# A change to a kernel

A Trainium2 kernel in Tile for eight cores. Each change is traced through the code before it is run; then its result is given, and at the end why.

## The inputs

From the reference program:

~~~python
kernel_name = 'mk_decoder_postln_d1_seqx_r4_e786a2'
~~~

The reference program's inputs, by name, type and shape, before any split over the cores:

~~~text
x: bfloat16 [16, 256, 256]
ctx_1024: bfloat16 [16, 256, 256]
L0_attn_qkv_w: bfloat16 [768, 256]
L0_attn_qkv_b: bfloat16 [768]
L0_attn_proj_w: bfloat16 [256, 256]
L0_attn_proj_b: bfloat16 [256]
L0_xattn_Wq: bfloat16 [256, 256]
L0_xattn_bq: bfloat16 [256]
L0_xattn_Wk: bfloat16 [256, 256]
L0_xattn_bk: bfloat16 [256]
L0_xattn_Wv: bfloat16 [256, 256]
L0_xattn_bv: bfloat16 [256]
L0_ffn_gate_w: bfloat16 [16, 256]
L0_ffn_w_gate_up: bfloat16 [16, 256, 256]
L0_ffn_w_down: bfloat16 [16, 128, 256]
L0_ffn_shared_w_gate: bfloat16 [704, 256]
L0_ffn_shared_w_up: bfloat16 [704, 256]
L0_ffn_shared_w_down: bfloat16 [256, 704]
L0_ffn_shared_gate_w: bfloat16 [1, 256]
~~~

## The kernel

This version passes the check below.

~~~python
import numpy as np
import ml_dtypes
import concourse.bass as bass
import concourse.tile as tile
from concourse import mybir
dt = mybir.dt
AF = mybir.ActivationFunctionType
ALU = mybir.AluOpType
AX = mybir.AxisListType
F32, BF, F16, F32R = dt.float32, dt.bfloat16, dt.float16, dt.float32r
EPS = 1e-5
def input_shard_spec():
    return {"ctx_1024": (("core_a", "core_b", "hbm"), None, None)}
def _tables():
    d = np.arange(128) % 16
    inv = 1.0 / 10000.0 ** (np.arange(0, 16, 2) / 16.0)
    ang = np.arange(256)[None, :] * inv[d % 8][:, None]
    cs = np.stack([np.cos(ang), np.sin(ang)], 1).astype(np.float32)
    perm = np.zeros((96, 192), np.float32)
    for i in range(64):
        perm[i, i] = 1.0
    for blk in range(4):
        for j in range(16):
            dst = 64 + blk * 16 + j
            if j < 8:
                perm[blk * 16 + j + 8, dst] = -1.0
            else:
                perm[blk * 16 + j - 8, dst] = 1.0
    for h in range(2):
        for rep in range(2):
            for j in range(16):
                perm[64 + 16 * h + j, 128 + 32 * h + 16 * rep + j] = 1.0
    return cs, perm
def kernel(tc, ins, outs):
    nc = tc.nc
    out = outs[0]
    cs_np, perm_np = _tables()
    bfn = ml_dtypes.bfloat16
    cs_d = nc.inline_tensor(cs_np, name="k_cs")
    perm_d = nc.inline_tensor(perm_np.astype(bfn), name="k_perm")
    idb_d = nc.inline_tensor(np.eye(128).astype(bfn), name="k_idb")
    idf_d = nc.inline_tensor(np.eye(128).astype(np.float32), name="k_idf")
    idh_d = nc.inline_tensor(np.eye(128).astype(np.float16), name="k_idh")
    negm = np.zeros((128, 1), np.float32)
    negm[np.arange(128) % 32 >= 16] = -1.0
    ng_d = nc.inline_tensor(negm, name="k_negm")
    selm = np.zeros((128, 4, 128), np.float32)
    for p in range(128):
        o = 64 * (p % 32 // 16) + p % 16
        if p % 64 < 32:
            selm[p, 0, o] = selm[p, 0, o + 32] = selm[p, 1, o + 16] = 1.0
        else:
            selm[p, 2, o] = selm[p, 2, o + 16] = selm[p, 3, o + 32] = 1.0
    sel_d = nc.inline_tensor(selm.astype(bfn), name="k_sel")
    onem = np.zeros((128, 1), np.float32)
    onem[[48, 112]] = 1.0
    one_d = nc.inline_tensor(onem, name="k_one")
    io_d = nc.inline_tensor(np.tile(np.arange(16, dtype=np.float32), (128, 1)), name="k_iota")
    V, S, G, T, SP = nc.vector, nc.scalar, nc.gpsimd, nc.tensor, nc.sync
    xf = ins["x"][:, :, :].rearrange("b n d -> (b n) d")
    cf = ins["ctx_1024"][:, :, :].rearrange("b n d -> (b n) d")
    qkvw, qkvb = ins["L0_attn_qkv_w"], ins["L0_attn_qkv_b"]
    from contextlib import ExitStack
    es = ExitStack()
    with es:
        cp = es.enter_context(tc.sbuf_pool(name="const", bufs=1))
        wk = es.enter_context(tc.sbuf_pool(name="work", bufs=2))
        def T1(shape, d, name):
            return cp.tile(shape, d, name=name)
        def W(shape, d, tag, bufs=None):
            return wk.tile(shape, d, tag=tag, name=tag, **({"bufs": bufs} if bufs else {}))
        pid = SP.partition_id()
        S.preload_act_table_set("natural_log_exp_and_others")
        wn = T1([96, 256], BF, "wn")
        bn = T1([96, 1], BF, "bn")
        for i in range(3):
            SP.dma_start(out=wn[32 * i:32 * i + 32, :], in_=qkvw[bass.ds(pid * 32 + 256 * i, 32), :])
        idb = T1([128, 128], BF, "idb")
        S.dma_start(out=idb[:], in_=idb_d[:, :])
        perm = T1([96, 192], BF, "perm")
        S.dma_start(out=perm[:], in_=perm_d[:, :])
        xs = [cp.tile([128, 16, 256], BF, tag=f"bigA{i}", name=f"xs{i}") for i in range(2)]
        xv = xf.rearrange("(n p) d -> p n d", p=128)
        for q in (0, 2, 1, 3, 4, 6, 5, 7):
            eng = S if q in (0, 1) else SP
            eng.dma_start(out=xs[q // 4][:, 4 * (q % 4):4 * (q % 4) + 4, :], in_=xv[:, 4 * q:4 * q + 4, :])
            if q == 2:
                bview = qkvb[:].rearrange("(n o) -> n o", o=1)
                for i in range(3):
                    SP.dma_start(out=bn[32 * i:32 * i + 32, :], in_=bview[bass.ds(pid * 32 + 256 * i, 32), :])
                cst = T1([128, 2, 256], F32, "cst")
                SP.dma_start(out=cst[:], in_=cs_d[:, :, :])
        QK = [T1([128, 2, 512], BF, f"QK{i}") for i in range(8)]
        sel = T1([128, 4, 128], BF, "sel")
        S.dma_start(out=sel[:], in_=sel_d[:, :, :])
        sel1 = T1([128, 1], F32, "sel1")
        S.dma_start(out=sel1[:], in_=one_d[:, :])
        ones = T1([128, 32], F16, "ones")
        G.memset(ones[:], 1.0)
        halfm = T1([128, 2], F32, "halfm")
        G.memset(halfm[:], -0.5)
        neg1 = T1([128, 1], F32, "neg1")
        G.memset(neg1[:], -1.0)
        xT = [cp.tile([128, 2, 2048], BF, tag=f"bigB{i}", name=f"xT{i}") for i in range(2)]
        VH = [T1([128, 4, 2, 32], F16, f"VH{i}") for i in range(8)]
        VL = [T1([128, 4, 2, 32], F16, f"VL{i}") for i in range(8)]
        wT = T1([128, 2, 192], BF, "wT")
        bA = T1([128, 2], F32, "bA")
        bvb = T1([128, 64], F32, "bvb")
        pools = []
        def P(shape, d, tag="mm", bufs=2):
            return pools[-1].tile(shape, d, tag=tag, name=tag, bufs=bufs)
        ps_ctx = tc.psum_pool(name="pq", bufs=1)
        pools.append(ps_ctx.__enter__())
        wz = T1([128, 512], BF, "wz")
        V.memset(wz[:], 0.0)
        def keep_warm(ps, n=1, w=512):
            for _ in range(n):
                T.matmul(ps, lhsT=wz[:, 0:128], rhs=wz[:, 0:w], start=True, stop=True)
        keep_warm(P([128, 512], F32, "v", 1)[:], 11)
        for c in range(2):
            ps = P([128, 192], F32)
            T.matmul(ps[:], lhsT=wn[:, 128 * c:128 * c + 128], rhs=perm[:], start=True, stop=True)
            V.tensor_copy(out=wT[:, c, :], in_=ps[:])
        def biases():
            ps = P([128, 128], F32)
            for k in range(2):
                T.matmul(ps[0:64, k:k + 1], lhsT=perm[:, 64 * k:64 * k + 64], rhs=bn[:], start=True, stop=True)
            for k in range(2):
                T.matmul(ps[64:128, k:k + 1], lhsT=perm[:, 64 * k:64 * k + 64], rhs=bn[:], start=True, stop=True)
            bnr = T1([96, 128], BF, "bnr")
            V.tensor_copy(out=bnr[:], in_=bn[:].to_broadcast([96, 128]))
            T.matmul(ps[:, 64:128], lhsT=bnr[:], rhs=perm[:, 128:192], start=True, stop=True)
            V.tensor_copy(out=bA[:], in_=ps[:, 0:2])
            V.tensor_copy(out=bvb[:], in_=ps[:, 64:128])
        csb = [cst[:, k, :].unsqueeze(1).to_broadcast([128, 2, 256]) for k in range(2)]
        HLs = {}
        def qA(i):
            bb, g = i // 2, i % 2
            for ab in range(2):
                ch = g + 2 * ab
                ps = P([128, 4, 2, 128], BF)
                for n in range(4):
                    for c in range(2):
                        T.transpose(ps[:, n, c, :], xs[bb][:, 4 * ch + n, 128 * c:128 * c + 128], idb[:])
                dst = xT[bb][:, :, 512 * ch:512 * ch + 512].rearrange("p c (n k) -> p n c k", n=4)
                if ab:
                    V.tensor_copy(out=dst, in_=ps[:])
                else:
                    S.copy(out=dst, in_=ps[:])
        def qB(i):
            bb, g = i // 2, i % 2
            if i == 0:
                biases()
            pAB = [P([128, 512], F32, "ab", 2) for _ in range(2)]
            for k in range(2):
                for c in range(2):
                    for ab in range(2):
                        tok = 512 * (g + 2 * ab)
                        T.matmul(pAB[k][64 * ab:64 * ab + 64, :], lhsT=wT[:, c, 64 * k:64 * k + 64], rhs=xT[bb][:, c, tok:tok + 512], start=c == 0, stop=c == 1)
            t1 = W([128, 512], F32, "t1")
            t2 = W([128, 512], F32, "t2")
            for k, t in ((0, t1), (1, t2)):
                V.scalar_tensor_tensor(out=t[:].rearrange("p (a b) -> p a b", a=2), in0=pAB[k][:].rearrange("p (a b) -> p a b", a=2), scalar=bA[:, k:k + 1], in1=csb[k], op0=ALU.add, op1=ALU.mult)
            R = W([128, 512], F32, "R")
            G.tensor_tensor(out=R[:], in0=t1[:], in1=t2[:], op=ALU.add)
            HL = W([128, 2, 512], BF, "HL")
            HLs[i] = (HL, R)
        def qH(i):
            HL, R = HLs[i]
            S.copy(out=HL[:, 0, :], in_=R[:])
        def qL(i):
            HL, R = HLs[i]
            V.tensor_tensor(out=HL[:, 1, :], in0=R[:], in1=HL[:, 0, :], op=ALU.subtract)
        def qC(i):
            bb, g = i // 2, i % 2
            HL = HLs[i][0]
            for qi in range(2):
                sB = [P([128, 512], F32, "sel", 3) for _ in range(2)]
                for w in range(2):
                    for ab in range(2):
                        T.matmul(sB[ab][:], lhsT=sel[64 * ab:64 * ab + 64, 2 * qi + w, :], rhs=HL[64 * ab:64 * ab + 64, w, :], start=w == 0, stop=w == 1)
                for ab in range(2):
                    qk = QK[4 * bb + g + 2 * ab]
                    if qi == 0:
                        S.copy(out=qk[:, 0, :], in_=sB[ab][:])
                    else:
                        S.activation(out=qk[:, 1, :], in_=sB[ab][:], func=AF.Identity, bias=sel1[:, 0:1])
        def qD(i):
            bb, g = i // 2, i % 2
            for ab in range(2):
                ch = g + 2 * ab
                ps = P([128, 4, 64], F32, "v", 1)
                for n in range(4):
                    for c in range(2):
                        T.matmul(ps[:, n, :], lhsT=xT[bb][:, c, 512 * ch + 128 * n:512 * ch + 128 * n + 128], rhs=wT[:, c, 128:192], start=c == 0, stop=c == 1)
                vf = W([128, 4, 64], F32, "vf")
                V.tensor_tensor(out=vf[:], in0=ps[:], in1=bvb[:].unsqueeze(1).to_broadcast([128, 4, 64]), op=ALU.add)
                vh, vl = VH[4 * bb + ch], VL[4 * bb + ch]
                G.tensor_copy(out=vh[:].rearrange("p n h d -> p n (h d)"), in_=vf[:])
                G.tensor_tensor(out=vl[:].rearrange("p n h d -> p n (h d)"), in0=vf[:], in1=vh[:].rearrange("p n h d -> p n (h d)"), op=ALU.subtract)
        YN = [T1([128, 4, 256], F16, f"YN{i}") for i in range(2)]
        nms, prd = {}, {}
        def a1(p, k):
            bb, bp = p // 4, p % 4
            if k == 0:
                nms[p] = W([128, 2, 2, 2], BF, "nm", 4)
            nm = nms[p]
            b = bp + 4 * k
            qk = QK[4 * bb + b // 2]
            o = 256 * (b % 2)
            s1 = [P([128, 2, 256], F32, "s1", 3) for _ in range(2)]
            keep_warm(s1[0][:].rearrange("p a b -> p (a b)"))
            for qt in range(2):
                for h in range(2):
                    T.matmul(s1[h][:, qt, :], lhsT=qk[64 * h:64 * h + 48, 0, o + 128 * qt:o + 128 * qt + 128], rhs=qk[64 * h:64 * h + 48, 1, o:o + 256], start=True, stop=True)
            for h in range(2):
                V.tensor_reduce(out=nm[:, :, k, h], in_=s1[h][:], axis=AX.X, op=ALU.max, negate=True)
        def a1m(p):
            bb, bp = p // 4, p % 4
            nm = nms[p]
            pm = P([4, 2, 128], BF, "s1", 3)
            for qt in range(2):
                T.transpose(pm[:, qt, :], nm[:, qt, :, :].rearrange("p k h -> p (k h)"), idb[:])
            mT = W([4, 256], BF, "mT", 4)
            V.tensor_copy(out=mT[:], in_=pm[:].rearrange("p q c -> p (q c)"))
            for k in range(2):
                b = bp + 4 * k
                qk = QK[4 * bb + b // 2]
                o = 256 * (b % 2)
                SP.dma_start(out=qk[:].rearrange("(h s) q c -> s h q c", h=2)[48, :, 0, o:o + 256], in_=mT[2 * k:2 * k + 2, :])
        def a2(p, k):
            bb, bp = p // 4, p % 4
            if k == 0:
                prd[p] = []
            b = bp + 4 * k
            qk = QK[4 * bb + b // 2]
            o = 256 * (b % 2)
            s2 = [P([128, 2, 256], F32, "s2", 2) for _ in range(2)]
            for kt in range(2):
                for h in range(2):
                    T.matmul(s2[h][:, kt, :], lhsT=qk[64 * h:64 * h + 49, 1, o + 128 * kt:o + 128 * kt + 128], rhs=qk[64 * h:64 * h + 49, 0, o:o + 256], start=True, stop=True)
            for h in range(2):
                pr = W([128, 2, 256], F16, "pr", 8)
                S.activation(out=pr[:], in_=s2[h][:], func=AF.Exp, scale=0.25)
                prd[p].append(pr)
        pvs = {}
        def a3(p):
            bb, bp = p // 4, p % 4
            oS = P([128, 2, 256], F32, "oS", 1)
            for j, kt in ((0, 0), (1, 0), (0, 1), (1, 1), (2, 0), (2, 1)):
                for gq in range(4):
                    k, h = gq // 2, gq % 2
                    b = bp + 4 * k
                    n = 2 * (b % 2) + kt
                    wts = (VH[4 * bb + b // 2][:, n, h, :], VL[4 * bb + b // 2][:, n, h, :], ones[:])[j]
                    T.matmul(oS[32 * gq:32 * gq + 32, j // 2, :], lhsT=wts, rhs=prd[p][gq][:, kt, :], start=kt == 0 and j != 1, stop=kt == 1 and j >= 1)
            oc = W([128, 2, 256], F32, "oc")
            S.copy(out=oc[:], in_=oS[:])
            rv = W([128, 256], F32, "rv")
            S.activation(out=rv[:], in_=oc[:, 1, :], func=AF.Ln)
            S.activation(out=rv[:], in_=rv[:], func=AF.Exp, scale=-1.0)
            yf = W([128, 256], F32, "yf")
            G.tensor_tensor(out=yf[:], in0=oc[:, 0, :], in1=rv[:], op=ALU.mult)
            yh = W([128, 256], F16, "yh")
            G.tensor_copy(out=yh[:], in_=yf[:])
            pvs[p] = (yh, yf)
        def a4(p):
            yh, yf = pvs[p]
            V.scalar_tensor_tensor(out=YN[p // 4][:, p % 4, :], in0=yh[:], scalar=negm[:, 0:1], in1=yf[:], op0=ALU.mult, op1=ALU.add)
        negm = T1([128, 1], F32, "negm")
        S.dma_start(out=negm[:], in_=ng_d[:, :])
        ET = mybir.EngineType
        ENG = {ET.PE, ET.DVE, ET.Activation, ET.Pool}
        region = tc.manual_schedule(engines=ENG)
        region.__enter__()
        qA(0)
        qB(0)
        qH(0)
        for i in range(4):
            if i < 3:
                qA(i + 1)
            qL(i)
            qC(i)
            if i < 3:
                qB(i + 1)
            qD(i)
            if i < 3:
                qH(i + 1)
        ps_ctx.__exit__(None, None, None)
        att_pool = tc.psum_pool(name="pa", bufs=1, reuse_waits="tile")
        pools.append(att_pool.__enter__())
        wnat = cp.tile([128, 16, 256], BF, tag="bigA1", name="wnat")
        nat = []
        def natural(key, name):
            t = wnat[:, 2 * len(nat):2 * len(nat) + 2, :]
            nat.append(t)
            SP.dma_start(out=t, in_=ins[key][:, :].rearrange("(n p) d -> p n d", p=128))
            return t
        wpn = natural("L0_attn_proj_w", "wpn")
        wqn = natural("L0_xattn_Wq", "wqn")
        wkn = natural("L0_xattn_Wk", "wkn")
        wvn = natural("L0_xattn_Wv", "wvn")
        cx = wnat[:, 8:12, :]
        SP.dma_start(out=cx, in_=cf.rearrange("(n p) d -> p n d", p=128))
        idf = T1([128, 128], F32, "idf")
        SP.dma_start(out=idf[:], in_=idf_d[:, :])
        idh = T1([128, 128], F16, "idh")
        SP.dma_start(out=idh[:], in_=idh_d[:, :])
        iot = T1([128, 16], F32, "iot")
        SP.dma_start(out=iot[:], in_=io_d[:, :])
        xl = T1([128, 4, 256], BF, "xl")
        SP.dma_start(out=xl[:], in_=xf[bass.ds(pid * 512, 512), :].rearrange("(t p) d -> p t d", p=128))
        pbb = T1([128, 256], BF, "pbb")
        SP.dma_start(out=pbb[:], in_=ins["L0_attn_proj_b"][:].rearrange("(o d) -> o d", o=1).to_broadcast([128, 256]))
        bvb2 = T1([128, 256], BF, "bvb2")
        SP.dma_start(out=bvb2[:], in_=ins["L0_xattn_bv"][:].rearrange("(o d) -> o d", o=1).to_broadcast([128, 256]))
        bqn = T1([128, 2, 1], BF, "bqn")
        with nc.allow_non_contiguous_dma(reason="tiny bias"):
            SP.dma_start(out=bqn[:], in_=ins["L0_xattn_bq"][:].rearrange("(c p o) -> p c o", p=128, o=1))
        gn = T1([17, 256], BF, "gn")
        SP.dma_start(out=gn[0:16, :], in_=ins["L0_ffn_gate_w"][:, :])
        SP.dma_start(out=gn[16:17, :], in_=ins["L0_ffn_shared_gate_w"][:, :])
        wgu = T1([128, 16, 2, 256], BF, "wgu")
        wd = T1([128, 16, 256], BF, "wd")
        sgu = cp.tile([128, 16, 256], BF, tag="bigA0", name="sgu")
        sgn, sun = sgu[:, 0:6, :], sgu[:, 6:12, :]
        for t, key in ((sgn, "L0_ffn_shared_w_gate"), (sun, "L0_ffn_shared_w_up")):
            SP.dma_start(out=t[:, 0:5, :], in_=ins[key][0:640, :].rearrange("(n p) d -> p n d", p=128))
            SP.dma_start(out=t[0:64, 5, :], in_=ins[key][640:704, :])
        sdn = T1([128, 2, 704], BF, "sdn")
        SP.dma_start(out=sdn[:], in_=ins["L0_ffn_shared_w_down"][:, :].rearrange("(n p) f -> p n f", p=128))
        for e in range(0, 16, 4):
            for c in range(2):
                SP.dma_start(out=wgu[:, e:e + 4, c, :], in_=ins["L0_ffn_w_gate_up"][e:e + 4, 128 * c:128 * c + 128, :].rearrange("e p f -> p e f"))
            SP.dma_start(out=wd[:, e:e + 4, :], in_=ins["L0_ffn_w_down"][e:e + 4, :, :].rearrange("e p f -> p e f"))
        wpJ = T1([128, 16, 256], F16, "wpJ")
        WvT = T1([128, 2, 256], BF, "WvT")
        Am = T1([128, 2, 256], F32R, "Am")
        ub = T1([128, 2], F32, "ub")
        cTb = T1([128, 2, 512], BF, "cTb")
        cTr = T1([128, 2, 512], F32R, "cTr")
        V2h = T1([128, 4, 256], BF, "V2h")
        V2l = T1([128, 4, 256], BF, "V2l")
        xpb = T1([128, 4, 256], F32, "xpb")
        gwT = T1([128, 2, 17], BF, "gwT")
        sgT = T1([128, 2, 704], BF, "sgT")
        suT = T1([128, 2, 704], BF, "suT")
        sdT = T1([128, 6, 256], BF, "sdT")
        def prep():
            WpT = T1([128, 2, 256], F16, "WpT")
            ps = P([128, 2, 2, 128], BF)
            for n in range(2):
                for c in range(2):
                    T.transpose(ps[:, c, n, :], wpn[:, n, 128 * c:128 * c + 128], idb[:])
            S.copy(out=WpT[:], in_=ps[:].rearrange("p c n k -> p c (n k)"))
            wp_d = nc.dram_tensor("wp_scratch", [256, 256], F16)
            SP.dma_start(out=wp_d[:, :].rearrange("(c p) e -> p c e", p=128), in_=WpT[:])
            for x in range(8):
                SP.dma_start(out=wpJ[16 * x:16 * x + 16, :, :], in_=wp_d[:, :].rearrange("(j d) e -> d j e", d=16))
            yield
            ps = P([128, 2, 2, 128], BF)
            for n in range(2):
                for c in range(2):
                    T.transpose(ps[:, c, n, :], wvn[:, n, 128 * c:128 * c + 128], idb[:])
            S.copy(out=WvT[:], in_=ps[:].rearrange("p c n k -> p c (n k)"))
            yield
            ps = P([128, 2, 256], F32)
            for c in range(2):
                for e in range(2):
                    T.matmul(ps[:, c, :], lhsT=wqn[:, e, 128 * c:128 * c + 128], rhs=wkn[:, e, :], start=e == 0, stop=e == 1)
            S.copy(out=Am[:], in_=ps[:])
            yield
            ps = P([128, 2], F32)
            for c in range(2):
                for e in range(2):
                    T.matmul(ps[:, c:c + 1], lhsT=wkn[:, e, 128 * c:128 * c + 128], rhs=bqn[:, e, :], start=e == 0, stop=e == 1)
            S.copy(out=ub[:], in_=ps[:])
            yield
            ps = P([128, 2, 4, 128], BF)
            for n in range(4):
                for c in range(2):
                    T.transpose(ps[:, c, n, :], cx[:, n, 128 * c:128 * c + 128], idb[:])
            S.copy(out=cTb[:], in_=ps[:].rearrange("p c n k -> p c (n k)"))
            G.tensor_copy(out=cTr[:], in_=cTb[:])
            for n in range(4):
                yield
                ps = P([128, 256], F32)
                for c in range(2):
                    T.matmul(ps[:], lhsT=cTb[:, c, 128 * n:128 * n + 128], rhs=WvT[:, c, :], start=c == 0, stop=c == 1)
                vf2 = W([128, 256], F32, "vf2", 1)
                V.tensor_tensor(out=vf2[:], in0=ps[:], in1=bvb2[:], op=ALU.add)
                G.tensor_copy(out=V2h[:, n, :], in_=vf2[:])
                G.tensor_tensor(out=V2l[:, n, :], in0=vf2[:], in1=V2h[:, n, :], op=ALU.subtract)
            for t in range(4):
                G.tensor_tensor(out=xpb[:, t, :], in0=xl[:, t, :], in1=pbb[:], op=ALU.add)
            yield
            ps = P([128, 2, 18], BF)
            for c in range(2):
                T.transpose(ps[:, c, 0:17], gn[:, 128 * c:128 * c + 128], idb[0:17, 0:17])
            S.copy(out=gwT[:], in_=ps[:, :, 0:17])
            for dst, src in ((sgT, sgn), (suT, sun)):
                for c in range(2):
                    yield
                    ps = P([128, 768], BF)
                    for n in range(6):
                        r = 128 if n < 5 else 64
                        T.transpose(ps[:, 128 * n:128 * n + r], src[0:r, n, 128 * c:128 * c + 128], idb[0:r, 0:r])
                    S.copy(out=dst[:, c, :], in_=ps[:, 0:704])
            for hf in range(2):
                yield
                ps = P([128, 3, 2, 128], BF)
                for k in range(3):
                    n = 3 * hf + k
                    r = 128 if n < 5 else 64
                    for c in range(2):
                        T.transpose(ps[0:r, k, c, :], sdn[:, c, 128 * n:128 * n + r], idb[:])
                if hf == 0:
                    S.copy(out=sdT[:, 0:3, :], in_=ps[:].rearrange("p k c j -> p k (c j)"))
                else:
                    S.copy(out=sdT[:, 3:5, :], in_=ps[:, 0:2, :, :].rearrange("p k c j -> p k (c j)"))
                    S.copy(out=sdT[0:64, 5, :], in_=ps[0:64, 2, :, :].rearrange("p c j -> p (c j)"))
            yield
        x1 = [T1([128, 2, 256], F32, f"x1_{i}") for i in range(2)]
        x1T = [T1([128, 2, 256], F32R, f"x1T_{i}") for i in range(2)]
        qqT = [T1([128, 2, 256], F32R, f"qqT_{i}") for i in range(2)]
        x2 = [T1([128, 2, 256], F32, f"x2_{i}") for i in range(2)]
        x2h = [T1([128, 2, 256], BF, f"x2h_{i}") for i in range(2)]
        x2l = [T1([128, 2, 256], BF, f"x2l_{i}") for i in range(2)]
        comb = [T1([128, 2, 17], BF, f"comb_{i}") for i in range(2)]
        combT = [T1([17, 256], BF, f"combT_{i}") for i in range(2)]
        cbc = [None, None]
        cbs = [T1([128, 1, 256], BF, f"cbs_{i}") for i in range(2)]
        mine = [T1([128, 2, 256], BF, f"mine_{i}") for i in range(2)]
        def ln2(dst, src):
            mv = W([128, 2, 2], F32, "mv")
            for h in range(2):
                st = W([128, 6], F32, "st")
                V.bn_stats(out=st[:], in_=src[:, h, :])
                V.bn_aggr(out=mv[:, h, :], in_=st[:])
            ve = W([128, 2], F32, "ve")
            V.tensor_scalar(out=ve[:], in0=mv[:, :, 1], scalar1=EPS, scalar2=None, op0=ALU.add)
            rs = W([128, 2], F32, "rs")
            G.tensor_tensor(out=rs[:], in0=ve[:], in1=halfm[:], op=ALU.pow)
            for h in range(2):
                V.tensor_scalar(out=dst[:, h, :], in0=src[:, h, :], scalar1=mv[:, h, 0:1], scalar2=rs[:, h:h + 1], op0=ALU.subtract, op1=ALU.mult)
        def chain(bb):
            pj = [P([128, 256], F32) for _ in range(2)]
            for j in range(16):
                for k in range(2):
                    for h in range(2):
                        gq = 2 * k + h
                        T.matmul(pj[h][64 * k:64 * k + 64, :], lhsT=YN[bb][32 * gq:32 * gq + 32, :, j:256:16], rhs=wpJ[32 * gq:32 * gq + 32, j, :], start=j == 0, stop=j == 15)
            r1 = W([128, 2, 256], F32, "r1", 1)
            for h in range(2):
                V.tensor_tensor(out=r1[:, h, :], in0=pj[h][:], in1=xpb[:, 2 * h + bb, :], op=ALU.add)
            ln2(x1[bb], r1)
            yield
            ps = P([128, 2, 2, 128], F32)
            for h in range(2):
                for c in range(2):
                    T.transpose(ps[:, c, h, :], x1[bb][:, h, 128 * c:128 * c + 128], idf[:])
            S.copy(out=x1T[bb][:], in_=ps[:].rearrange("p c h k -> p c (h k)"))
            yield
            ps = P([128, 2, 256], F32)
            for c2 in range(2):
                for c in range(2):
                    T.matmul(ps[:, c2, :], lhsT=Am[:, c, 128 * c2:128 * c2 + 128], rhs=x1T[bb][:, c, :], start=c == 0, stop=c == 1)
            S.activation(out=qqT[bb][:, 0, :], in_=ps[:, 0, :], func=AF.Identity, bias=ub[:, 0:1])
            S.activation(out=qqT[bb][:, 1, :], in_=ps[:, 1, :], func=AF.Identity, bias=ub[:, 1:2])
            yield
            sc = P([128, 2, 256], F32)
            for h in range(2):
                for c in range(2):
                    T.matmul(sc[:, h, :], lhsT=qqT[bb][:, c, 128 * h:128 * h + 128], rhs=cTr[:, c, 256 * h:256 * h + 256], start=c == 0, stop=c == 1)
            mx = W([128, 2], F32, "mx")
            V.tensor_reduce(out=mx[:], in_=sc[:], axis=AX.X, op=ALU.max, negate=True)
            mx2 = W([128, 2], F32, "mx2")
            V.tensor_scalar(out=mx2[:], in0=mx[:], scalar1=0.0625, scalar2=None, op0=ALU.mult)
            ee = W([128, 2, 256], F16, "ee", 1)
            sm = W([128, 2], F32, "sm")
            for h in range(2):
                S.activation(out=ee[:, h, :], in_=sc[:, h, :], func=AF.Exp, bias=mx2[:, h:h + 1], scale=0.0625, accum_out=sm[:, h:h + 1])
            rsm = W([128, 2], F32, "rsm")
            V.reciprocal(out=rsm[:], in_=sm[:])
            yield
            ps = P([128, 2, 2, 128], F16)
            for h in range(2):
                for c in range(2):
                    T.transpose(ps[:, h, c, :], ee[:, h, 128 * c:128 * c + 128], idh[:])
            eT = W([128, 2, 2, 128], F16, "eT", 1)
            S.copy(out=eT[:], in_=ps[:])
            yield
            ps = P([128, 2, 256], F32)
            for h in range(2):
                for kt in range(2):
                    T.matmul(ps[:, h, :], lhsT=eT[:, h, kt, :], rhs=V2h[:, 2 * h + kt, :], start=kt == 0, stop=False)
                    T.matmul(ps[:, h, :], lhsT=eT[:, h, kt, :], rhs=V2l[:, 2 * h + kt, :], start=False, stop=kt == 1)
            r2 = W([128, 2, 256], F32, "r1", 1)
            for h in range(2):
                V.scalar_tensor_tensor(out=r2[:, h, :], in0=ps[:, h, :], scalar=rsm[:, h:h + 1], in1=x1[bb][:, h, :], op0=ALU.mult, op1=ALU.add)
            ln2(x2[bb], r2)
            yield
            ps = P([128, 2, 2, 128], F32)
            for h in range(2):
                for c in range(2):
                    T.transpose(ps[:, c, h, :], x2[bb][:, h, 128 * c:128 * c + 128], idf[:])
            pv = ps[:].rearrange("p c h k -> p c (h k)")
            S.copy(out=x2h[bb][:], in_=pv)
            V.tensor_tensor(out=x2l[bb][:], in0=pv, in1=x2h[bb][:], op=ALU.subtract)
            yield
            ps = P([128, 2, 17], F32)
            for h in range(2):
                k = 0
                for src in (x2h[bb], x2l[bb]):
                    for c in range(2):
                        T.matmul(ps[:, h, :], lhsT=src[:, c, 128 * h:128 * h + 128], rhs=gwT[:, c, :], start=k == 0, stop=k == 3)
                        k += 1
            lg = W([128, 2, 17], F32, "lg")
            V.tensor_copy(out=lg[:], in_=ps[:])
            yield
            m8 = W([128, 2, 8], F32, "m8")
            i8 = W([128, 2, 8], dt.uint32, "i8")
            for h in range(2):
                V.max_with_indices(out_max=m8[:, h, :], out_indices=i8[:, h, :], in_=lg[:, h, 0:16])
            fi = W([128, 2, 2], F32, "fi")
            V.tensor_copy(out=fi[:], in_=i8[:, :, 0:2])
            df = W([128, 2, 2], F32, "df")
            V.tensor_tensor(out=df[:, :, 0:1], in0=m8[:, :, 1:2], in1=m8[:, :, 0:1], op=ALU.subtract)
            V.tensor_scalar(out=df[:, :, 1:2], in0=lg[:, :, 16:17], scalar1=-1.0, scalar2=60.0, op0=ALU.mult, op1=ALU.min)
            yield
            ex = W([128, 2, 2], F32, "ex")
            S.activation(out=ex[:], in_=df[:], func=AF.Exp)
            e1 = W([128, 2, 2], F32, "e1")
            V.tensor_scalar(out=e1[:], in0=ex[:], scalar1=1.0, scalar2=None, op0=ALU.add)
            w1 = W([128, 2, 2], F32, "w1")
            V.reciprocal(out=w1[:], in_=e1[:])
            w2 = W([128, 2, 1], F32, "w2")
            V.tensor_tensor(out=w2[:], in0=w1[:, :, 0:1], in1=ex[:, :, 0:1], op=ALU.mult)
            ma = W([128, 2, 16], F32, "ma")
            mb = W([128, 2, 16], F32, "mb")
            for h in range(2):
                V.tensor_scalar(out=ma[:, h, :], in0=iot[:], scalar1=fi[:, h, 0:1], scalar2=w1[:, h, 0:1], op0=ALU.is_equal, op1=ALU.mult)
                V.tensor_scalar(out=mb[:, h, :], in0=iot[:], scalar1=fi[:, h, 1:2], scalar2=w2[:, h, :], op0=ALU.is_equal, op1=ALU.mult)
            V.tensor_tensor(out=comb[bb][:, :, 0:16], in0=ma[:], in1=mb[:], op=ALU.add)
            V.tensor_copy(out=comb[bb][:, :, 16:17], in_=w1[:, :, 1:2])
            yield
            pt = P([17, 2, 128], BF)
            for h in range(2):
                T.transpose(pt[:, h, :], comb[bb][:, h, :], idb[:])
            V.tensor_copy(out=combT[bb][:], in_=pt[:].rearrange("p h k -> p (h k)"))
            cd = nc.dram_tensor(f"comb_scratch{bb}", [17, 256], BF)
            SP.dma_start(out=cd[:, :], in_=combT[bb][:])
            cbc[bb] = cp.tile([128, 16, 256], BF, tag=f"bigB{bb}", name=f"cbc{bb}")
            SP.dma_start(out=cbs[bb][:], in_=cd[16:17, :].rearrange("(o e) t -> o e t", o=1).to_broadcast([128, 1, 256]))
            for e0 in (0, 8):
                SP.dma_start(out=cbc[bb][:, e0:e0 + 8, :], in_=cd[e0:e0 + 8, :].rearrange("(o e) t -> o e t", o=1).to_broadcast([128, 8, 256]))
        def adv(gen, n=1):
            for _ in range(n):
                if gen is not None:
                    next(gen, None)
        pg_ = prep()
        c0 = chain(0)
        a1(0, 0)
        a1(0, 1)
        a1m(0)
        a1(1, 0)
        a1(1, 1)
        a1m(1)
        for p in range(9):
            gen = pg_ if p < 5 else c0
            n = 2 if p < 4 else 1
            if p + 2 < 8:
                a1(p + 2, 0)
            adv(gen, n)
            if p < 8:
                a2(p, 0)
            if p == 4:
                adv(pg_, 99)
            adv(gen)
            if p + 2 < 8:
                a1(p + 2, 1)
            adv(gen)
            if p < 8:
                a2(p, 1)
            adv(gen)
            if p >= 1:
                a3(p - 1)
            if p + 2 < 8:
                a1m(p + 2)
            if p >= 1:
                a4(p - 1)
            adv(gen, n)
        adv(c0, 99)
        att_pool.__exit__(None, None, None)
        pools.append(es.enter_context(tc.psum_pool(name="pm", bufs=1, reuse_waits="tile")))
        c1 = chain(1)
        def moe(bb, gen, lag, heng):
            y = [P([128, 256], F32, f"y{h}", 1) for h in range(2)]
            blocks = [("s", n) for n in range(6)] + [("e", e) for e in range(16)]
            hs = {}
            def gu(bi):
                kind, i = blocks[bi]
                r = 64 if (kind, i) == ("s", 5) else 128
                pg = P([128, 2, 256], F32, "pg", 3)
                for q in range(2):
                    for c in range(2):
                        if kind == "s":
                            lw = (sgT, suT)[q][:, c, 128 * i:128 * i + r]
                        else:
                            lw = wgu[:, i, c, 128 * q:128 * q + 128]
                        T.matmul(pg[0:r, q, :], lhsT=lw, rhs=x2h[bb][:, c, :], start=c == 0, stop=c == 1)
                sg = W([128, 256], BF, "sg")
                S.activation(out=sg[0:r, :], in_=pg[0:r, 0, :], func=AF.Silu)
                h1 = W([128, 256], BF, "h1", 8)
                V.tensor_tensor(out=h1[0:r, :], in0=sg[0:r, :], in1=pg[0:r, 1, :], op=ALU.mult)
                hs[bi] = (h1, r)
            def sc_(bi):
                kind, i = blocks[bi]
                h1, r = hs[bi]
                h2 = W([128, 256], BF, "h2", 4)
                heng.tensor_tensor(out=h2[0:r, :], in0=h1[0:r, :], in1=(cbs[bb][0:r, 0, :] if kind == "s" else cbc[bb][0:r, i, :]), op=ALU.mult)
                hs[bi] = (h2, r)
            def dn(bi):
                kind, i = blocks[bi]
                h2, r = hs[bi]
                for h in range(2):
                    rw = sdT[0:r, i, :] if kind == "s" else wd[:, i, :]
                    T.matmul(y[h][:], lhsT=h2[0:r, 128 * h:128 * h + 128], rhs=rw, start=bi == 0, stop=bi == 21)
            done, scd = 0, 0
            for bi in range(22):
                gu(bi)
                adv(gen)
                L = lag if bi < 12 else max(2, lag - (bi - 12))
                while scd <= bi - L + 1 and scd <= bi:
                    sc_(scd)
                    scd += 1
                while done <= bi - L:
                    dn(done)
                    done += 1
            while done < 22:
                if scd < 22:
                    sc_(scd)
                    scd += 1
                dn(done)
                done += 1
            adv(gen, 99)
            r3 = W([128, 2, 256], F32, "r1", 1)
            for h in range(2):
                V.tensor_tensor(out=r3[:, h, :], in0=y[h][:], in1=x2[bb][:, h, :], op=ALU.add)
            ln2(mine[bb], r3)
        moe(0, c1, 6, G)
        region.__exit__(None, None, None)
        region = tc.manual_schedule(engines=ENG)
        region.__enter__()
        moe(1, None, 2, V)
        region.__exit__(None, None, None)
        of = out[:, :, :].rearrange("b n d -> (b n) d").rearrange("(r h bb p) d -> p bb r h d", r=8, h=2, bb=2)
        for bb in range(2):
            every = cp.tile([128, 8, 512], BF, tag=f"bigA{bb}", name=f"every{bb}")
            with tc.collective(replica_groups=[list(range(8))], shared_outs=[every[:]], sems=1) as cc:
                (recv,) = cc.sems
                cc.remote_dma_broadcast_einops(every[:], mine[bb][:].rearrange("p t d -> p (t d)"), remote_sem=recv, repeat="R p f -> S p R f")
                cc.wait_inc(recv, 16, acquire=[every[:]])
            for r in range(8):
                SP.dma_start(out=of[:, bb, r, :, :], in_=every[:, r, :].rearrange("p (t d) -> p t d", t=2))
~~~

## The check

Each version is built for the chip and then run in the instruction-level simulator with its race detector on. The run must end, and the outputs must be finite and agree with the reference within bounds. A version can fail by a data race, a semaphore race, a deadlock, NaN or inf, wrong values, a read of memory that it has not written, or a refusal by the build. The simulator fills memory that was never written with NaN and refuses most reads of bytes that still belong to an earlier tile. Tile gives a tile its slot at its first write; tiles of one tag take their slots in the order in which the code first writes them, while other ready work may be reordered; a deadlock over slots is found when the kernel is built.

## Change 1, to the kernel above

~~~diff
--- before.py
+++ after.py
@@ -110,14 +110,14 @@
         pools = []
         def P(shape, d, tag="mm", bufs=2):
             return pools[-1].tile(shape, d, tag=tag, name=tag, bufs=bufs)
-        ps_ctx = tc.psum_pool(name="pq", bufs=1)
-        pools.append(ps_ctx.__enter__())
+        att_pool = tc.psum_pool(name="pa", bufs=1)
+        pools.append(att_pool.__enter__())
         wz = T1([128, 512], BF, "wz")
         V.memset(wz[:], 0.0)
         def keep_warm(ps, n=1, w=512):
             for _ in range(n):
                 T.matmul(ps, lhsT=wz[:, 0:128], rhs=wz[:, 0:w], start=True, stop=True)
-        keep_warm(P([128, 512], F32, "v", 1)[:], 11)
+        keep_warm(P([128, 512], F32, "oS", 1)[:], 11)
         for c in range(2):
             ps = P([128, 192], F32)
             T.matmul(ps[:], lhsT=wn[:, 128 * c:128 * c + 128], rhs=perm[:], start=True, stop=True)
@@ -139,7 +139,7 @@
             bb, g = i // 2, i % 2
             for ab in range(2):
                 ch = g + 2 * ab
-                ps = P([128, 4, 2, 128], BF)
+                ps = P([128, 4, 2, 128], BF, *(("mm", 2) if bb == 0 else ("s1", 3)))
                 for n in range(4):
                     for c in range(2):
                         T.transpose(ps[:, n, c, :], xs[bb][:, 4 * ch + n, 128 * c:128 * c + 128], idb[:])
@@ -152,7 +152,7 @@
             bb, g = i // 2, i % 2
             if i == 0:
                 biases()
-            pAB = [P([128, 512], F32, "ab", 2) for _ in range(2)]
+            pAB = [P([128, 512], F32, "s1", 3) for _ in range(2)]
             for k in range(2):
                 for c in range(2):
                     for ab in range(2):
@@ -176,7 +176,7 @@
             bb, g = i // 2, i % 2
             HL = HLs[i][0]
             for qi in range(2):
-                sB = [P([128, 512], F32, "sel", 3) for _ in range(2)]
+                sB = [P([128, 512], F32, "s2", 2) for _ in range(2)]
                 for w in range(2):
                     for ab in range(2):
                         T.matmul(sB[ab][:], lhsT=sel[64 * ab:64 * ab + 64, 2 * qi + w, :], rhs=HL[64 * ab:64 * ab + 64, w, :], start=w == 0, stop=w == 1)
@@ -190,7 +190,7 @@
             bb, g = i // 2, i % 2
             for ab in range(2):
                 ch = g + 2 * ab
-                ps = P([128, 4, 64], F32, "v", 1)
+                ps = P([128, 4, 64], F32, "oS", 1)
                 for n in range(4):
                     for c in range(2):
                         T.matmul(ps[:, n, :], lhsT=xT[bb][:, c, 512 * ch + 128 * n:512 * ch + 128 * n + 128], rhs=wT[:, c, 128:192], start=c == 0, stop=c == 1)
@@ -213,7 +213,7 @@
             keep_warm(s1[0][:].rearrange("p a b -> p (a b)"))
             for qt in range(2):
                 for h in range(2):
-                    T.matmul(s1[h][:, qt, :], lhsT=qk[64 * h:64 * h + 48, 0, o + 128 * qt:o + 128 * qt + 128], rhs=qk[64 * h:64 * h + 48, 1, o:o + 256], start=True, stop=True)
+                    T.matmul(s1[h][:, qt, :], lhsT=qk[64 * h:64 * h + 64, 0, o + 128 * qt:o + 128 * qt + 128], rhs=qk[64 * h:64 * h + 64, 1, o:o + 256], start=True, stop=True)
             for h in range(2):
                 V.tensor_reduce(out=nm[:, :, k, h], in_=s1[h][:], axis=AX.X, op=ALU.max, negate=True)
         def a1m(p):
@@ -239,7 +239,7 @@
             s2 = [P([128, 2, 256], F32, "s2", 2) for _ in range(2)]
             for kt in range(2):
                 for h in range(2):
-                    T.matmul(s2[h][:, kt, :], lhsT=qk[64 * h:64 * h + 49, 1, o + 128 * kt:o + 128 * kt + 128], rhs=qk[64 * h:64 * h + 49, 0, o:o + 256], start=True, stop=True)
+                    T.matmul(s2[h][:, kt, :], lhsT=qk[64 * h:64 * h + 64, 1, o + 128 * kt:o + 128 * kt + 128], rhs=qk[64 * h:64 * h + 64, 0, o:o + 256], start=True, stop=True)
             for h in range(2):
                 pr = W([128, 2, 256], F16, "pr", 8)
                 S.activation(out=pr[:], in_=s2[h][:], func=AF.Exp, scale=0.25)
@@ -274,22 +274,6 @@
         ENG = {ET.PE, ET.DVE, ET.Activation, ET.Pool}
         region = tc.manual_schedule(engines=ENG)
         region.__enter__()
-        qA(0)
-        qB(0)
-        qH(0)
-        for i in range(4):
-            if i < 3:
-                qA(i + 1)
-            qL(i)
-            qC(i)
-            if i < 3:
-                qB(i + 1)
-            qD(i)
-            if i < 3:
-                qH(i + 1)
-        ps_ctx.__exit__(None, None, None)
-        att_pool = tc.psum_pool(name="pa", bufs=1, reuse_waits="tile")
-        pools.append(att_pool.__enter__())
         wnat = cp.tile([128, 16, 256], BF, tag="bigA1", name="wnat")
         nat = []
         def natural(key, name):
@@ -456,11 +440,16 @@
                 V.tensor_tensor(out=r1[:, h, :], in0=pj[h][:], in1=xpb[:, 2 * h + bb, :], op=ALU.add)
             ln2(x1[bb], r1)
             yield
+            yield
+            yield
+            yield
+            yield
             ps = P([128, 2, 2, 128], F32)
             for h in range(2):
                 for c in range(2):
                     T.transpose(ps[:, c, h, :], x1[bb][:, h, 128 * c:128 * c + 128], idf[:])
             S.copy(out=x1T[bb][:], in_=ps[:].rearrange("p c h k -> p c (h k)"))
+            yield
             yield
             ps = P([128, 2, 256], F32)
             for c2 in range(2):
@@ -468,6 +457,7 @@
                     T.matmul(ps[:, c2, :], lhsT=Am[:, c, 128 * c2:128 * c2 + 128], rhs=x1T[bb][:, c, :], start=c == 0, stop=c == 1)
             S.activation(out=qqT[bb][:, 0, :], in_=ps[:, 0, :], func=AF.Identity, bias=ub[:, 0:1])
             S.activation(out=qqT[bb][:, 1, :], in_=ps[:, 1, :], func=AF.Identity, bias=ub[:, 1:2])
+            yield
             yield
             sc = P([128, 2, 256], F32)
             for h in range(2):
@@ -484,12 +474,15 @@
             rsm = W([128, 2], F32, "rsm")
             V.reciprocal(out=rsm[:], in_=sm[:])
             yield
+            yield
+            yield
             ps = P([128, 2, 2, 128], F16)
             for h in range(2):
                 for c in range(2):
                     T.transpose(ps[:, h, c, :], ee[:, h, 128 * c:128 * c + 128], idh[:])
             eT = W([128, 2, 2, 128], F16, "eT", 1)
             S.copy(out=eT[:], in_=ps[:])
+            yield
             yield
             ps = P([128, 2, 256], F32)
             for h in range(2):
@@ -501,6 +494,10 @@
                 V.scalar_tensor_tensor(out=r2[:, h, :], in0=ps[:, h, :], scalar=rsm[:, h:h + 1], in1=x1[bb][:, h, :], op0=ALU.mult, op1=ALU.add)
             ln2(x2[bb], r2)
             yield
+            yield
+            yield
+            yield
+            yield
             ps = P([128, 2, 2, 128], F32)
             for h in range(2):
                 for c in range(2):
@@ -508,6 +505,7 @@
             pv = ps[:].rearrange("p c h k -> p c (h k)")
             S.copy(out=x2h[bb][:], in_=pv)
             V.tensor_tensor(out=x2l[bb][:], in0=pv, in1=x2h[bb][:], op=ALU.subtract)
+            yield
             yield
             ps = P([128, 2, 17], F32)
             for h in range(2):
@@ -544,6 +542,8 @@
                 V.tensor_scalar(out=mb[:, h, :], in0=iot[:], scalar1=fi[:, h, 1:2], scalar2=w2[:, h, :], op0=ALU.is_equal, op1=ALU.mult)
             V.tensor_tensor(out=comb[bb][:, :, 0:16], in0=ma[:], in1=mb[:], op=ALU.add)
             V.tensor_copy(out=comb[bb][:, :, 16:17], in_=w1[:, :, 1:2])
+            yield
+            yield
             yield
             pt = P([17, 2, 128], BF)
             for h in range(2):
@@ -559,38 +559,64 @@
             for _ in range(n):
                 if gen is not None:
                     next(gen, None)
+        def att(b, gen, n):
+            a1(b, 0)
+            adv(gen, n)
+            a1(b, 1)
+            adv(gen, n)
+            a1(b + 1, 0)
+            a1m(b)
+            adv(gen, n)
+            a1(b + 1, 1)
+            adv(gen, n)
+            for i in range(6):
+                if i + 2 < 4:
+                    a1(b + i + 2, 0)
+                if i == 0:
+                    a1m(b + 1)
+                if i < 4:
+                    a2(b + i, 0)
+                adv(gen, n)
+                if i + 2 < 4:
+                    a1(b + i + 2, 1)
+                    adv(gen, n)
+                if i < 4:
+                    a2(b + i, 1)
+                    adv(gen, n)
+                if 1 <= i < 5:
+                    a3(b + i - 1)
+                if i + 2 < 4:
+                    a1m(b + i + 2)
+                if i >= 2:
+                    a4(b + i - 2)
+                adv(gen, n)
+        def qkv(i, tg):
+            qA(i)
+            adv(tg)
+            qB(i)
+            qH(i)
+            adv(tg)
+            qA(i + 1)
+            qL(i)
+            adv(tg)
+            qB(i + 1)
+            qC(i)
+            adv(tg)
+            qH(i + 1)
+            qD(i)
+            adv(tg)
+            qL(i + 1)
+            qC(i + 1)
+            adv(tg)
+            qD(i + 1)
+            adv(tg)
         pg_ = prep()
         c0 = chain(0)
-        a1(0, 0)
-        a1(0, 1)
-        a1m(0)
-        a1(1, 0)
-        a1(1, 1)
-        a1m(1)
-        for p in range(9):
-            gen = pg_ if p < 5 else c0
-            n = 2 if p < 4 else 1
-            if p + 2 < 8:
-                a1(p + 2, 0)
-            adv(gen, n)
-            if p < 8:
-                a2(p, 0)
-            if p == 4:
-                adv(pg_, 99)
-            adv(gen)
-            if p + 2 < 8:
-                a1(p + 2, 1)
-            adv(gen)
-            if p < 8:
-                a2(p, 1)
-            adv(gen)
-            if p >= 1:
-                a3(p - 1)
-            if p + 2 < 8:
-                a1m(p + 2)
-            if p >= 1:
-                a4(p - 1)
-            adv(gen, n)
+        qkv(0, None)
+        att(0, pg_, 1)
+        adv(pg_, 99)
+        qkv(2, c0)
+        att(4, c0, 1)
         adv(c0, 99)
         att_pool.__exit__(None, None, None)
         pools.append(es.enter_context(tc.psum_pool(name="pm", bufs=1, reuse_waits="tile")))
~~~

### Trace

**Step 1. The diff, hunk by hunk.**
- PSUM: pool `pq` becomes `att_pool` "pa", opened at the start without `reuse_waits`. The warm-up tile moves from tag `v` to `oS`.
- `qA`: PSUM tag is `mm` (2) for batch 0 and `s1` (3) for batch 1.
- `qB`: `ab` becomes `s1`. `qC`: `sel` becomes `s2`. `qD`: `v` becomes `oS`.
- `a1` and `a2`: contraction rows 48 and 49 become 64.
- The block that ran `qA(0)` to `qD(3)` ahead of the `wnat` loads is removed, with the pool swap.
- `chain`: extra `yield` lines only.
- New `att` and `qkv`. The new order is `qkv(0, None)`, `att(0, pg_, 1)`, `adv(pg_, 99)`, `qkv(2, c0)`, `att(4, c0, 1)`, `adv(c0, 99)`.

**Step 2. PSUM banks.** The tags are `mm` 2, `s1` 3, `s2` 2 and `oS` 1, which makes 8 banks of 2 KiB. The largest tiles are [128,512] F32 and [128,4,2,128] BF, both 2048 bytes per partition. The pool fits in the 8 banks per partition. The `pm` pool opens only after `att_pool.__exit__`.

**Step 3. Tag `s1` with 3 slots.** Within `qkv(2, c0)`, `qA(2)` takes two single tiles, each read by one copy on S or V. `qB(2)` then holds two while both `scalar_tensor_tensor` calls read them. `a1` holds two and `a1m` one. Every reader is issued inside the function that fills the tile, so no more than two need to live at once and no later-issued reader is awaited. This tag closes.

**Step 4. 64-row contraction.** Are rows 48 to 63 written? `qC` copies all 128 partitions of `sB` into `qk[:, 0, :]` and `qk[:, 1, :]`. `selm` sets outputs at `o`, `o+16` and `o+32` with `o = 64*(...)+p%16`, so output rows 48 to 63 of each half have zero columns and come out 0. `sel1` adds 1 at rows 48 and 112 of index 1. In `a1`, row 48 contributes 0·1 and rows 49 to 63 contribute 0·0. In `a2`, row 48 holds the negated maximum times 1 and the rest is 0. The values are unchanged, and operands start at partitions 0 and 64.

**Step 5. `att` loop and its SBUF rings.** With b=0, before the loop, pairs 0 and 1 get `a1`, and `a1m(0)`. Trip i=0: `a1(2,0)`, `a1m(1)`, `a2(0,0)`, `a1(2,1)`, `a2(0,1)`, `a1m(2)`. Trip i=1: `a1(3,*)`, `a2(1,*)`, `a3(0)`, `a1m(3)`. Eight `pr` tiles exist, and `a2(2)` at i=2 needs the four that `a3(0)` released. At i=2, `a3(1)` then `a4(0)`; at i=3 the third `yh` reuses the slot freed by `a4(0)`. The last trip, i=5, runs only `a4(3)`. `nm` and `mT` have 4 slots for four pairs. The bookkeeping is sound.

**Step 6. SBUF tags shared by batch inputs and later weights.** The removed block contained every read of `xs`. It used to precede `wnat = cp.tile([128, 16, 256], BF, tag="bigA1", name="wnat")`. Now the reads follow. The tag list, each with `bufs=1`:
- `bigA0`: `xs0`, then `sgu`.
- `bigA1`: `xs1`, then `wnat`.
- `bigB0`: `xT0`, then `cbc0`.
- `bigB1`: `xT1`, then `cbc1`.

**Step 7. `bigA0`.** `xs0` is read by `qA(0)` and `qA(1)`, both inside `qkv(0, None)`. The `sgu` loads are written earlier in the code, on SP, which is not in `ENG`. `sgu` is first consumed in `prep`, in `att(0, ...)`, after `qkv(0)`. The load waits for `xs0`'s release, which depends only on PE work that precedes the consumer, so no cycle arises there.

**Step 8. `bigA1`.** Who still reads `xs1`? `qA(i)` uses `xs[bb]` with `bb = i // 2`, so `qA(2)` and `qA(3)` run `T.transpose(ps[:, n, c, :], xs[bb][:, 4 * ch + n, ...], idb[:])` on `xs[1]`. Those are issued from `qkv(2, c0)`. `xs1` is first written by the opening loads q=4..7, so it owns the single slot, and `wnat` needs it at its first write, the `SP.dma_start(out=t, ...)` for `L0_attn_proj_w`. That slot is released only after all accessors of `xs1`, including the `qA(3)` transposes.

**Step 9. Who waits for `wnat`?** The first `adv(gen, n)` in `att(0, pg_, 1)`, after `a1(0, 0)`, runs `prep` to its first yield, issuing `T.transpose(ps[:, c, n, :], wpn[:, n, ...], idb[:])`. `wpn` is `wnat[:, 0:2, :]`. The remaining prep parts read `wqn`, `wkn`, `wvn` and `cx`, also slices of `wnat`, and are all issued before `qkv(2, c0)`.

Could PE take `qA(2)` first? `region = tc.manual_schedule(engines=ENG)` with `ET.PE` in `ENG` encloses both, from before the `wnat` tile until after `moe(0, ...)`; PE therefore keeps the written order, and matmuls on the TensorEngine start and complete in program order. The cycle is: `prep`'s first transpose waits for the `wpn` load; the load waits for the `bigA1` slot; the slot waits for `qA(2)` and `qA(3)`; these stand behind `prep` on PE. No schedule of SP alters it.

**Step 10. Remaining places.** `bigB0`: `cbc0` is written late in `chain(0)`, after `qB(1)` and `qD(1)` last read `xT0`. `bigB1`: `cbc1` belongs to `chain(1)`, after everything. `YN[0]` is full by `a4(3)` before `c0` first advances in `qkv(2, c0)`. The extra yields change interleaving only: each `mm` tile in `chain` is consumed before its next yield, so `qkv(2)` and `att(4)` find no held slot.

**Step 11. Weighing.** The row extension and PSUM merge hold. The `bigA1` reuse is certain on every schedule: `wnat` cannot obtain its slot until PE passes work that itself waits for `wnat`. A read of `wnat`'s bytes by `qA(2)` is not reached, since the load never gets the slot. The forecast is a deadlock over slots, reported when the kernel is built.

Verdict before the run: it deadlocks (chance of passing: 4 in 100).

### Result

The version deadlocked.

~~~text
concourse.bass_interp.DeadlockException: Deadlock detected!
Tile wnat_195 (needed by I-196, InstDMACopy from kernel.py::282) is waiting for a slot of tag 'bigA1' of pool 'const' (bufs=1); all of that tag's slots are held by xs1_113.
Tile every0_2392 (needed by I-2394, InstRemoteDMABroadcastHostgenTriggerAnt from kernel.py::687) is waiting for a slot of tag 'bigA0' of pool 'const' (bufs=1); all of that tag's slots are held by sgu_220.
If the tiles on a line above must be live at the same time, raise bufs= for their tag or give some of them another tag.
Core 0, ins I-456, InstMatmult from kernel.py::339 deadlocked waiting for instruction I-196, InstDMACopy from kernel.py::282 to complete in instruction I-456
Core 0, ins I-457, InstMatmult from kernel.py::339 deadlocked waiting for instruction I-196, InstDMACopy from kernel.py::282 to complete in instruction I-457
Core 0, ins I-457, InstMatmult from kernel.py::339 deadlocked waiting for instruction I-456, InstMatmult from kernel.py::339 to start in instruction I-457
Core 0, ins I-458, InstMatmult from kernel.py::339 deadlocked waiting for instruction I-456, InstMatmult from kernel.py::339 to start in instruction I-458
Core 0, ins I-459, InstMatmult from kernel.py::339 deadlocked waiting for instruction I-458, InstMatmult from concourse/kernel
~~~

## Why change 1 failed

Another version passed the same check. Against the failing version:

~~~diff
--- before.py
+++ after.py
@@ -274,7 +274,7 @@
         ENG = {ET.PE, ET.DVE, ET.Activation, ET.Pool}
         region = tc.manual_schedule(engines=ENG)
         region.__enter__()
-        wnat = cp.tile([128, 16, 256], BF, tag="bigA1", name="wnat")
+        wnat = cp.tile([128, 16, 256], BF, tag="bigA0", name="wnat")
         nat = []
         def natural(key, name):
             t = wnat[:, 2 * len(nat):2 * len(nat) + 2, :]
@@ -307,11 +307,6 @@
         SP.dma_start(out=gn[16:17, :], in_=ins["L0_ffn_shared_gate_w"][:, :])
         wgu = T1([128, 16, 2, 256], BF, "wgu")
         wd = T1([128, 16, 256], BF, "wd")
-        sgu = cp.tile([128, 16, 256], BF, tag="bigA0", name="sgu")
-        sgn, sun = sgu[:, 0:6, :], sgu[:, 6:12, :]
-        for t, key in ((sgn, "L0_ffn_shared_w_gate"), (sun, "L0_ffn_shared_w_up")):
-            SP.dma_start(out=t[:, 0:5, :], in_=ins[key][0:640, :].rearrange("(n p) d -> p n d", p=128))
-            SP.dma_start(out=t[0:64, 5, :], in_=ins[key][640:704, :])
         sdn = T1([128, 2, 704], BF, "sdn")
         SP.dma_start(out=sdn[:], in_=ins["L0_ffn_shared_w_down"][:, :].rearrange("(n p) f -> p n f", p=128))
         for e in range(0, 16, 4):
@@ -383,6 +378,13 @@
             for c in range(2):
                 T.transpose(ps[:, c, 0:17], gn[:, 128 * c:128 * c + 128], idb[0:17, 0:17])
             S.copy(out=gwT[:], in_=ps[:, :, 0:17])
+            yield
+        def prep2():
+            sgu = cp.tile([128, 16, 256], BF, tag="bigA1", name="sgu")
+            sgn, sun = sgu[:, 0:6, :], sgu[:, 6:12, :]
+            for t, key in ((sgn, "L0_ffn_shared_w_gate"), (sun, "L0_ffn_shared_w_up")):
+                SP.dma_start(out=t[:, 0:5, :], in_=ins[key][0:640, :].rearrange("(n p) d -> p n d", p=128))
+                SP.dma_start(out=t[0:64, 5, :], in_=ins[key][640:704, :])
             for dst, src in ((sgT, sgn), (suT, sun)):
                 for c in range(2):
                     yield
@@ -616,8 +618,21 @@
         att(0, pg_, 1)
         adv(pg_, 99)
         qkv(2, c0)
-        att(4, c0, 1)
-        adv(c0, 99)
+        both = [c0, prep2()]
+        def mix():
+            live = True
+            while live:
+                live = False
+                for g in both:
+                    try:
+                        next(g)
+                        live = True
+                    except StopIteration:
+                        pass
+                yield
+        mx_ = mix()
+        att(4, mx_, 1)
+        adv(mx_, 99)
         att_pool.__exit__(None, None, None)
         pools.append(es.enter_context(tc.psum_pool(name="pm", bufs=1, reuse_waits="tile")))
         c1 = chain(1)
~~~

The message says `wnat_195` waits for a slot of tag `bigA1` (`bufs=1`) held by `xs1_113`. `xs1` is read by the transposes of `qA(2)` and `qA(3)`, which change 1 places in `qkv(2, c0)`. `wnat` takes the same tag and is loaded by `SP.dma_start(out=t, ...)`. Its first reader is `T.transpose(ps[:, c, n, :], wpn[:, n, ...], idb[:])`, issued from `prep` inside `att(0, pg_, 1)`, ahead of `qkv(2, c0)`.

`tc.manual_schedule(engines=ENG)` keeps PE in written order. So `prep`'s transposes (I-456 on) wait for the load I-196, the load waits for `xs1`, and `xs1` waits for transposes behind `prep` on PE. The code and the message show the one slot of the tag and its holder; that a slot is released only after all accessors of its tile is Tile's rule.

Before the change, the block `qA(0)`…`qD(3)` read all of `xs1` before `wnat` was needed. The `every0`/`sgu` line is a likely consequence: `sgu`'s readers stand later in the blocked `prep`.

The repair is a cure. `wnat` goes to `bigA0`, whose `xs0` is read only in `qkv(0, None)`. `sgu` goes to `bigA1`, with its loads and readers in `prep2`, first advanced in `att(4, mx_, 1)` after `qkv(2, c0)`.

The build stops while the instructions are being ordered, so no program exists and nothing reaches a chip.

The trace in hindsight. The forecast was right. Steps 8 and 9 decided it, and the message names the same tile, tag and holder.

Step 6 is incomplete: "`bigA0`: `xs0`, then `sgu`" and "`bigA1`: `xs1`, then `wnat`". Each tag has a third tile, `every0` and `every1`, from `tag=f"bigA{bb}"`. The message's second line concerns `every0`, which the trace did not account for; it is likely downstream of the same cycle.

The other counts hold on recount: 2+3+2+1 = 8 banks, and the `pr`, `nm`, `mT` and `yh` rings. Step 7's placing of `sgu`'s first reader in `att(0, ...)` also holds.

The passing version keeps the PSUM tags and the 64-row matmuls, so its pass bears out steps 2 to 4 in the simulator. No step rested on left-out lines.

To carry over. When readers of a tile whose tag has one slot (`bufs=1`) are moved later under a fixed engine order, list every tile sharing its tag and check that the next tile's first reader on that engine comes after the last reader of the one before it.
